# A change to a kernel

A Trainium2 kernel in raw Bass. Each change is traced through the code before it is run; then its result is given, and at the end why.

## The inputs

From the reference program:

~~~python
kernel_name = 'mk_conv_preact_d4_conv_nhwc64_99d737'
~~~

The reference program's inputs, by name, type and shape:

~~~text
x: float32 [4, 128, 64, 64]
L0_conv_W_in: float32 [256, 64]
L0_conv_conv_w: float32 [128, 4]
L0_conv_conv_b: float32 [128]
L0_conv_W_x: float32 [36, 128]
L0_conv_W_dt: float32 [128, 4]
L0_conv_b_dt: float32 [128]
L0_conv_A_log: float32 [128, 16]
L0_conv_Dp: float32 [128]
L0_conv_W_out: float32 [64, 128]
L1_conv_W_in: float32 [256, 64]
L1_conv_conv_w: float32 [128, 4]
L1_conv_conv_b: float32 [128]
L1_conv_W_x: float32 [36, 128]
L1_conv_W_dt: float32 [128, 4]
L1_conv_b_dt: float32 [128]
L1_conv_A_log: float32 [128, 16]
L1_conv_Dp: float32 [128]
L1_conv_W_out: float32 [64, 128]
L2_conv_conv_w: float32 [16, 128]
L2_conv_W1: float32 [3456, 3456]
L2_conv_b1: float32 [3456]
L2_conv_W2: float32 [3456, 3328]
L2_conv_b2: float32 [3328]
L2_conv_out_w: float32 [128, 13]
~~~

## The kernel

This version passes the check below. Parts that the changes do not touch are left out, as marked.

~~~python
import concourse.bass as bass
from concourse import mybir
from contextlib import ExitStack
fp32 = mybir.dt.float32
fp32r = mybir.dt.float32r
fp16 = mybir.dt.float16
bf16 = mybir.dt.bfloat16
ALU = mybir.AluOpType
ACT = mybir.ActivationFunctionType
AX = mybir.AxisListType
EXP_LN_TABLES = "natural_log_exp_and_others"
P = 128
B, T, N, F = 4, 128, 64, 64
PIX = N * F
G = F // 2
D = 128
S = 16
R = 4
TAPS = 4
BANK = 512
def wait(eng, sem, value):
    if isinstance(value, int) and value <= 0:
        return
    eng.wait_ge(sem, value)
# ... lines 25 to 32 left out
    def sb(self, name, shape, dt=fp32):
        return self.stack.enter_context(self.nc.sbuf_tensor(f"{self.tag}_{name}", shape, dt))
    def ps(self, name, shape, dt=fp32):
        return self.stack.enter_context(self.nc.psum_tensor(f"{self.tag}_{name}", shape, dt))
# ... lines 37 to 48 left out
            def _(sp):
                for s in self.taken:
                    sp.sem_clear(s)
        return self.stack.__exit__(*e)
def group_norm_stats(nc, sem, tag, X, C, scale_g, bias_g):
    with Memory(nc, tag) as m:
# ... lines 55 to 71 left out
        with nc.Block() as block:
# ... lines 73 to 108 left out
            def _(pe):
                pe.wait_ge(s_chain, 1)
                nc.tensor.matmul(mean_ps[:, 0:B * G], C["mean_of_pairs"][:, :], pair_sum[:, :],
                                 start=True, stop=True).then_inc(s_mean, 1)
                pe.wait_ge(s_chain, 6)
                nc.tensor.matmul(var_ps[:, 0:B * G], C["mean_of_sums"][:, :], spread[:, :],
                                 start=True, stop=True).then_inc(s_var, 1)
            @block.scalar
            def _(act):
                act.wait_ge(s_chain, 7)
                nc.scalar.activation(root[:, :], var[:, :], ACT.Sqrt).then_inc(s_root, 1)
def mamba_weights(nc, sem, tag, W, C, M):
    with Memory(nc, tag + "w") as m:
# ... lines 122 to 131 left out
        z_ps = m.ps("z_ps", [P, BANK])
        x_ps = m.ps("x_ps", [P, BANK])
# ... lines 134 to 138 left out
        s_turn = sem(f"{tag}_weights_transposed")
# ... lines 140 to 142 left out
        with nc.Block() as block:
            @block.sync
            def _(sp):
# ... lines 146 to 156 left out
            def _(act):
                act.wait_ge(s_load, 9 * 16)
                nc.scalar.activation(M["A"][:, :], M["A"][:, :], ACT.Exp).then_inc(s_exp, 1)
            @block.vector
            def _(dve):
                dve.wait_ge(s_load, 9 * 16)
                for k in range(TAPS):
                    back = TAPS - 1 - k
                    nc.vector.tensor_scalar(taps[:, back // 2, back % 2, :], w_in[:, 0, :], cw[:, k:k + 1], None,
                                            ALU.mult).then_inc(s_taps, 1)
                nc.vector.tensor_copy(taps[:, 2, 0, :], w_in[:, 1, :]).then_inc(s_taps, 1)
                nc.vector.tensor_scalar(M["neg_conv_b"][:, :], M["conv_b"][:, :], -1.0, None, ALU.mult)
                nc.vector.tensor_scalar(M["diag_Dp"][:, :], C["ident"][:, :], dp[:, 0:1], None, ALU.mult)
                dve.wait_ge(s_exp, 1)
                nc.vector.tensor_scalar(M["A"][:, :], M["A"][:, :], -1.0, None, ALU.mult)
# ... lines 172 to 180 stand in the diff
            @block.tensor
            def _(pe):
                pe.wait_ge(s_load, 9 * 16)
                pe.wait_ge(s_taps, TAPS + 1)
                ident = C["ident"]
                for k in range(2):
                    last = nc.tensor.transpose(tap_ps[:, k * D:(k + 1) * D],
                                               taps[:, k, :, :].rearrange("p c f -> p (c f)"), ident[:, :])
                last.then_inc(s_turn, 1)
                nc.tensor.transpose(z_ps[0:F, 0:D], taps[:, 2, 0, :], ident[:, :]).then_inc(s_turn, 1)
                nc.tensor.transpose(x_ps[:, 0:R + 2 * S], wx[:, :],
                                    ident[0:R + 2 * S, 0:R + 2 * S]).then_inc(s_turn, 1)
# ... lines 193 to 196 left out
def mamba_norm(nc, sem, tag, scale_g, bias_g, C, scale_c, bias_c):
    with Memory(nc, tag + "n") as m:
        rows = m.sb("rows", [1, 2, B, 2, F])
# ... lines 200 to 202 left out
        with nc.Block() as block:
            @block.vector
            def _(dve):
# ... lines 206 to 216 left out
            def _(pe):
                pe.wait_ge(s_rows, 8)
                for k in range(2):
                    for b in range(B):
                        nc.tensor.matmul(cols[:, k * B + b:k * B + b + 1],
                                         rows[0:1, k, b, :, :].rearrange("p c f -> p (c f)"),
                                         C["one"][0:1, 0:1], start=True, stop=True).then_inc(s_cols, 1)
CHUNK_N = 8
CHUNKS = B * N // CHUNK_N
# ... lines 226 to 543 stand in the diff
        def behind(c, par, s, lag):
# ... lines 545 to 557 stand in the diff
            act_unit(act, c, par, s)
            if prep:
# ... lines 560 to 607 stand in the diff
                for k in range(S):
                    act_prep(act, 0, 0, k)
                run(act, act_both)
            @block.vector
            def _(dve):
# ... lines 613 to 623 stand in the diff
                nc.gpsimd.memset(zero[:, :], 0.0).then_inc(s_edge, 1)
                for slot in range(DECAYS):
                    nc.gpsimd.memset(decay[:, slot, :].rearrange("p (q t) -> p q t", t=T)[:, :, 0:1],
                                     0.0).then_inc(s_zero, 1)
# ... lines 628 to 634 stand in the diff
ROWS = GRID * GRID * B
TOP = L // 10
OC = P // 10 + 1
HID = TOP * P + L
KT = HID // P
OUT = L * OC
WCOLS = 4 * BANK
WSLOTS = 4
ROWS_PER_BANK = 16
def top_blocks(nc, sem, tag, X, C, W, scale_g, bias_g):
    with Memory(nc, tag) as m:
# ... lines 646 to 659 left out
        xt = m.sb("xt", [P, 4, 2, P])
# ... lines 661 to 682 left out
        with Memory(nc, tag + "a") as a:
# ... lines 684 to 696 left out
            s_turn = sem(f"{tag}_choice_turned")
            s_pick = sem(f"{tag}_picker_ready")
            s_xt = sem(f"{tag}_block_turned")
# ... lines 700 to 703 left out
                def _(sp):
                    sp.dma_start(conv_w, W["conv_w"]).then_inc(s_load, 16)
                    sp.dma_start(out_w, W["out_w"]).then_inc(s_load, 16)
                    for i in range(WSLOTS):
                        load_tile(sp, i)
                @block.gpsimd
                def _(pool):
                    nc.gpsimd.memset(shift, 0.0).then_inc(s_clear, 1)
# ... lines 712 to 931 left out
    kept = {2: nc.dram_tensor(f"{tag}_kept2", (P, B * n2), fp32, kind="Internal").ap(),
            4: nc.dram_tensor(f"{tag}_kept4", (P, B * n4), fp32, kind="Internal").ap()}
# ... lines 934 to 937 left out
        for scale, n in ((4, n4), (2, n2)):
# ... lines 939 to 943 left out
        move(nc, sem, tag + "back", [(result[k][:, :, :].rearrange("p b n -> p (b n)"), kept[k]) for k in (2, 4)])
        for scale in (2, 4):
# ... lines 946 to 950 left out
        def _(sp):
            for dst, src in pairs:
                sp.dma_start(dst, src).then_inc(s, 16)
            sp.wait_ge(s, 16 * len(pairs))
def average(nc, sem, tag, X, pooled, scale_g, bias_g):
    with Memory(nc, tag + "v") as m:
        pair = m.sb("pair", [P, N * G])
# ... lines 958 to 985 left out
def attention(nc, sem, tag, C, n, small, full, small_out):
    W = min(BANK, n)
    NB = n // W
# ... lines 989 to 994 left out
    with Memory(nc, tag) as m:
# ... lines 996 to 1005 left out
        ident = m.sb("ident16", [P, P], fp16)
# ... lines 1007 to 1021 left out
        s_one = sem(f"{tag}_ones_set")
# ... lines 1023 to 1044 left out
        s_out = sem(f"{tag}_normalised")
        s_x = sem(f"{tag}_x_updated")
# ... lines 1047 to 1087 left out
            nc.tensor.transpose(t_ps[0:MT, 0:P], row_max[:, :], C["ident"][:, :]).then_inc(s_rt, 1)
# ... lines 1089 to 1147 left out
        def pe_sum(pe, block, par):
            wait(pe, s_log, block)
            if adders:
                wait(pe, s_add, (block + 1) * ADDS)
            for k in range(2):
                src = acc[k][:, par, :] if adders else e[:, k, :]
                last = nc.tensor.matmul(sum_ps[:, 0:W], ones[:, :], src, start=(k == 0), stop=(k == 1))
            last.then_inc(s_sum, 1)
# ... lines 1156 to 1207 left out
        SUM_AT, INVERSE_AT, OUT_AT, UPDATE_AT = 4, 5, 6, 7
# ... lines 1209 to 1249 left out
        with nc.Block() as block_:
            @block_.sync
            def _(sp):
                for b in range(B):
                    sp_close(sp, b)
# ... lines 1255 to 1270 left out
            def _(act):
                act.preload_act_table_set(EXP_LN_TABLES)
                act_close(act, 0)
                for b in range(B):
                    blocks(act, act_block, b)
                    act_inverse(act, (b + 1) * NB - 1, PAR)
                    if b + 1 < B:
                        act_close(act, b + 1)
            @block_.vector
            def _(dve):
                nc.vector.memset(ones[:, :], 1.0).then_inc(s_one, 1)
                nc.vector.memset(ones_row[:, :], 1.0).then_inc(s_one, 1)
                nc.vector.tensor_copy(ident[:, :], C["ident"][:, :]).then_inc(s_one, 1)
# ... lines 1284 to 1297 left out
            def _(pool):
                for b in range(B):
                    blocks(pool, pool_block, b)
                    pool_out(pool, b, NB - 1, (b + 1) * NB - 1, PAR)
def enlarge(nc, sem, tag, X, small, scale):
    w = N // scale
    half = scale // 2
    far = [(half - k - 0.5) / scale for k in range(half)]
    with Memory(nc, tag) as m:
        part = m.sb("part", [P, N * w])
# ... lines 1308 to 1310 left out
        with nc.Block() as block:
            @block.vector
            def _(dve):
# ... lines 1314 to 1327 left out
                for b in range(B):
                    src = small[:, b, :].rearrange("p (h w) -> p h w", w=w)
                    stretch(src, tall[:, :].rearrange("p (h s w) -> p h s w", s=scale, w=w),
                            part[:, 0:w * w].rearrange("p (h w) -> p h w", w=w))
                    stretch(tall[:, :].rearrange("p (h w) -> p w h", w=w),
                            wide[:, :].rearrange("p (h w s) -> p w s h", w=w, s=scale),
                            part[:, :].rearrange("p (h w) -> p w h", w=w))
                    xb = X[:, b * PIX:(b + 1) * PIX]
                    done(nc.vector.tensor_tensor(xb, xb, wide[:, :], ALU.add))
                    dve.wait_ge(s_step, n_step[0])
def constants(nc, sem, C, x, X):
# ... lines 1339 to 1369 stand in the diff
        @block.sync
        def _(sp):
            for b in range(B):
                sp.dma_start(out[b].rearrange("t n f -> t (n f)"), X[:, b * PIX:(b + 1) * PIX]).then_inc(s, 16)
            sp.wait_ge(s, B * 16)
def program(nc, ins, out):
    stack = ExitStack()
    with stack:
        def sem(name):
            return stack.enter_context(nc.semaphore(name))
        def sb(name, shape, dt=fp32):
            return stack.enter_context(nc.sbuf_tensor(name, shape, dt))
        X = sb("X", [P, B * PIX])
        C = {"ident": sb("ident", [P, P]), "mean_of_pairs": sb("mean_of_pairs", [P, P]),
             "mean_of_sums": sb("mean_of_sums", [P, P]), "one": sb("one", [P, P])}
# ... lines 1385 to 1397 stand in the diff
                    scale_c = lm.sb("scale_c", [P, CHUNKS])
                    bias_c = lm.sb("bias_c", [P, CHUNKS])
                    W = {k: ins[f"L{layer}_conv_{k}"] for k in
                         ("W_in", "conv_w", "conv_b", "W_x", "W_dt", "b_dt", "A_log", "Dp", "W_out")}
                    mamba_weights(nc, sem_l, tag, W, C, M)
                    group_norm_stats(nc, sem_l, tag + "g", X, C, scale_g, bias_g)
                    mamba_norm(nc, sem_l, tag, scale_g, bias_g, C, scale_c, bias_c)
                    mamba_layer(nc, sem_l, tag, X, C, M, scale_c, bias_c)
        group_norm_stats(nc, sem, "l2g", X, C, scale_g, bias_g)
        top_blocks(nc, sem, "l2", X, C, {k: ins[f"L2_conv_{k}"] for k in
                   ("conv_w", "W1", "b1", "W2", "b2", "out_w")}, scale_g, bias_g)
        group_norm_stats(nc, sem, "l3g", X, C, scale_g, bias_g)
# ... lines 1410 to 1424 left out
~~~

## The check

Each version is built for the chip and then run in the instruction-level simulator with its race detector on. The run must end, and the outputs must be finite and agree with the reference within bounds. A version can fail by a data race, a semaphore race, a deadlock, NaN or inf, wrong values, a read of memory that it has not written, or a refusal by the build. The simulator fills memory that was never written with NaN and refuses most reads of bytes that still belong to an earlier tile.

## Change 1, to the kernel above

~~~diff
--- before.py
+++ after.py
@@ -172,9 +172,11 @@
                 dve.wait_ge(s_turn, 5)
                 nc.vector.tensor_copy(wdt_t[:, :], dt_ps[0:R, 0:D]).then_inc(s_wdt, 1)
                 nc.vector.tensor_copy(M["w_u"][:, :], tap_ps[:, 0:2 * D])
-                nc.vector.tensor_copy(M["w_z"][:, :], z_ps[0:F, 0:D])
+                nc.vector.tensor_copy(M["w_z"][0:F, :], z_ps[0:F, 0:D])
+                nc.vector.memset(M["w_z"][F:P, :], 0.0)
                 for part in range(4):
-                    nc.vector.tensor_copy(M["w_bc"][:, part * 2 * S:(part + 1) * 2 * S], x_ps[:, R:R + 2 * S])
+                    nc.vector.tensor_copy(M["w_bc"][:, part * 2 * S:part * 2 * S + S], x_ps[:, R + part // 2 * S:R + part // 2 * S + S])
+                    nc.vector.tensor_copy(M["w_bc"][:, part * 2 * S + S:(part + 1) * 2 * S], x_ps[:, R:R + S])
                 nc.vector.tensor_copy(M["w_out"][:, :], out_ps[:, 0:F])
                 dve.wait_ge(s_fused, 1)
                 nc.vector.tensor_copy(M["w_dt"][:, :], f_ps[:, 0:D])
@@ -226,318 +228,276 @@
 COLS = CHUNK_N * F
 HALF = CHUNK_N // 2 * T
 TOK = 2 * HALF
-PARTS = 4 * 2 * S
-PREP_PE = ["turn"] + [f"{k}{h}" for h in range(2) for k in ("u", "z", "dt", "bc")]
-SHIFT = 5
+BLOCK = 2 * S
 LAG = 3
-DECAYS, DRIVES, STATES, C_ROWS, PRODUCTS = 2, 2, 2, 4, 4
-OUT_AT, ADD_AT = 12, 14
-PAIRED = (3, 15)
+PAIRS, DECAYS, STATES, C_ROWS = 2, 4, 4, 4
+C_AT = 2 * BLOCK
+GATE_AT, OUT_AT, ADD_AT = 2, 14, 15
+LOAD_AT, C_WRITE_AT = 8, 11
 def mamba_layer(nc, sem, tag, X, C, M, scale_c, bias_c):
+    c_dram = nc.dram_tensor(f"{tag}_c_rows", (2, S, TOK), fp32, kind="Internal").ap()
     with Memory(nc, tag) as m:
         xs = m.sb("xs", [P, CHUNK_N, 2, F])
-        xt = m.sb("xt", [P, 2, HALF])
-        zero = m.sb("zero", [P, CHUNK_N // 2])
-        u = m.sb("u", [P, 2, TOK])
+        xt = m.sb("xt", [P, TOK])
+        zero = m.sb("zero", [P, CHUNK_N])
+        u = m.sb("u", [P, TOK])
         dt = m.sb("dt", [P, 2, TOK])
         dtu = m.sb("dtu", [P, 2, TOK])
         sz = m.sb("sz", [P, 2, TOK])
-        bc = m.sb("bc", [PARTS, 2, TOK], bf16)
-        rest = m.sb("rest", [PARTS, HALF])
-        gu = m.sb("gu", [P, HALF])
-        gz = m.sb("gz", [P, HALF])
-        ed = m.sb("ed", [P, HALF])
-        pos = m.sb("pos", [P, HALF])
-        one_e = m.sb("one_e", [P, HALF])
-        ln_e = m.sb("ln_e", [P, HALF])
-        lost = m.sb("lost", [P, HALF])
+        bc = m.sb("bc", [P, 2, TOK], fp32r)
+        c_out = m.sb("c_out", [P, TOK])
+        gu = m.sb("gu", [P, TOK])
+        gz = m.sb("gz", [P, TOK])
+        ln_e = m.sb("ln_e", [P, TOK])
+        pos = m.sb("pos", [P, TOK])
         decay = m.sb("decay", [P, DECAYS, TOK])
-        drive = m.sb("drive", [P, DRIVES, TOK])
         state = m.sb("state", [P, STATES, TOK])
         c_row = m.sb("c_row", [P, C_ROWS, TOK])
-        hc = m.sb("hc", [P, PRODUCTS, TOK])
         yz = m.sb("yz", [P, TOK])
-        b_ps = [m.ps(f"b_ps{h}", [P, BANK]) for h in range(2)]
-        c_ps = [m.ps(f"c_ps{h}", [P, BANK]) for h in range(2)]
-        y_ps = [m.ps(f"y_ps{h}", [P, BANK]) for h in range(2)]
-        even_ps = m.ps("even_ps", [P, BANK])
-        odd_ps = m.ps("odd_ps", [P, BANK])
+        b_ps = [m.ps(f"b_ps{i}", [P, TOK]) for i in range(PAIRS)]
+        y_ps = m.ps("y_ps", [P, TOK])
+        prep_ps = m.ps("prep_ps", [P, TOK])
         s_xs = sem(f"{tag}_xs_loaded")
-        s_prep = sem(f"{tag}_prep_product")
+        s_turn = sem(f"{tag}_x_turned")
         s_edge = sem(f"{tag}_edges_cleared")
         s_xtr = sem(f"{tag}_xt_read_in")
         s_xt = sem(f"{tag}_xt_ready")
-        s_su = sem(f"{tag}_sigmoid_u")
-        s_sz = sem(f"{tag}_sigmoid_z")
+        s_pu = sem(f"{tag}_u_product")
+        s_gu = sem(f"{tag}_sigmoid_u")
         s_u = sem(f"{tag}_u_ready")
-        s_szr = sem(f"{tag}_silu_z_ready")
-        s_abs = sem(f"{tag}_dt_abs_relu_exp")
+        s_pbc = sem(f"{tag}_bc_product")
+        s_hi = sem(f"{tag}_bc_high")
+        s_cc = sem(f"{tag}_c_copied")
+        s_lo = sem(f"{tag}_bc_low")
+        s_cw = sem(f"{tag}_c_written")
+        s_pdt = sem(f"{tag}_dt_matmul")
+        s_pos = sem(f"{tag}_dt_relu")
+        s_abs = sem(f"{tag}_dt_abs_exp")
+        s_ln = sem(f"{tag}_ln_ready")
         s_one = sem(f"{tag}_one_plus_e")
-        s_ln = sem(f"{tag}_ln_ready")
         s_lost = sem(f"{tag}_lost_ready")
         s_log1p = sem(f"{tag}_log1p_ready")
         s_dt = sem(f"{tag}_dt_ready")
         s_dtu = sem(f"{tag}_dtu_ready")
-        s_hi = sem(f"{tag}_bc_high")
-        s_rest = sem(f"{tag}_bc_rest")
-        s_mid = sem(f"{tag}_bc_middle")
-        s_lo = sem(f"{tag}_bc_low")
+        s_pz = sem(f"{tag}_z_product")
+        s_gz = sem(f"{tag}_sigmoid_z")
+        s_sz = sem(f"{tag}_silu_z_ready")
         s_zero = sem(f"{tag}_starts_cleared")
         s_b = sem(f"{tag}_b_row")
-        s_c = sem(f"{tag}_c_row")
         s_decay = sem(f"{tag}_decay_ready")
         s_drive = sem(f"{tag}_drive_ready")
         s_scan = sem(f"{tag}_state_ready")
-        s_crow = sem(f"{tag}_c_copied")
+        s_crow = [sem(f"{tag}_c_row_loaded_{i}") for i in range(C_ROWS)]
         s_hc = sem(f"{tag}_hc_ready")
-        s_pair = sem(f"{tag}_pair_added")
         s_y = sem(f"{tag}_y_summed")
         s_yz = sem(f"{tag}_yz_ready")
         s_out = sem(f"{tag}_out_product")
         s_x = sem(f"{tag}_x_updated")
-        NPREP = len(PREP_PE)
         def half(h):
             return slice(h * HALF, (h + 1) * HALF)
-        def prep_at(c, name):
-            return c * NPREP + PREP_PE.index(name) + 1
-        def pairs_done(c, s):
-            return c * len(PAIRED) + PAIRED.index(s) + 1
-        def load_xs(sp, c):
-            wait(sp, s_prep, prep_at(c - 1, "turn"))
-            src = X[:, bass.ds(c * COLS, COLS)].rearrange("p (n f) -> p n f", f=F)
+        def load_xs(sp, n):
+            wait(sp, s_turn, n)
+            src = X[:, bass.ds(n * COLS, COLS)].rearrange("p (n f) -> p n f", f=F)
             sp.dma_start(xs[:, :, 0, :], src).then_inc(s_xs, 16)
             sp.dma_start(xs[1:P, :, 1, :], src[0:P - 1]).then_inc(s_xs, 16)
-        def pe_prep(pe, c, par, k):
-            ident = C["ident"]
+        def write_c(sp, n, par):
+            wait(sp, s_cc, n + 1)
+            sp.dma_start(c_dram[par], c_out[C_AT:C_AT + S, :]).then_inc(s_cw, 16)
+        def load_c(sp, c, par, s):
+            unit = c * S + s
+            if s == 0:
+                wait(sp, s_cw, 16 * (c + 1))
+            wait(sp, s_hc, unit + 1 - C_ROWS)
+            sp.dma_start(c_row[:, s % C_ROWS, :], c_dram[par, s].partition_broadcast(P)).then_inc(s_crow[s % C_ROWS], 16)
+        def pe_prep(pe, n, par, k):
             if k == 0:
-                wait(pe, s_xs, 32 * (c + 1))
-                wait(pe, s_rest, 2 * c)
-                wait(pe, s_x, c - 2)
-                for h, bank in enumerate((even_ps, odd_ps)):
-                    for j in range(CHUNK_N // 2):
-                        last = nc.tensor.transpose(bank[:, j * T:(j + 1) * T],
-                                                   xs[:, h * CHUNK_N // 2 + j, :, :].rearrange("p k f -> p (k f)"),
-                                                   ident[:, :])
-                last.then_inc(s_prep, 1)
-            for h in range(2):
-                at = k - SHIFT * h
-                if at == 1:
-                    if h == 0:
-                        wait(pe, s_xt, 2 * (c + 1))
-                    else:
-                        wait(pe, s_abs, 3 * (2 * c) + 2)
-                    src = xt[:, h, :].rearrange("p (j t) -> p j t", t=T)
-                    dst = odd_ps[:, :].rearrange("p (j t) -> p j t", t=T)
-                    for pair in range(2):
-                        back = 2 * pair
-                        last = nc.tensor.matmul(dst[:, :, back:T], M["w_u"][:, pair * D:(pair + 1) * D],
-                                                src[:, :, 0:T - back], start=(pair == 0), stop=(pair == 1))
-                    last.then_inc(s_prep, 1)
-                if at == 2:
-                    if h == 1:
-                        wait(pe, s_rest, 2 * c + 1)
-                    nc.tensor.matmul(even_ps[:, :], M["w_z"][:, :], xt[0:F, h, :],
-                                     start=True, stop=True).then_inc(s_prep, 1)
-                if at == 4:
-                    wait(pe, s_u, 2 * c + h + 1)
-                    nc.tensor.matmul(odd_ps[:, :], M["w_dt"][:, :], u[:, par, half(h)],
-                                     start=True, stop=True).then_inc(s_prep, 1)
-                if at == 5:
-                    wait(pe, s_szr, 2 * c + h + 1)
-                    nc.tensor.matmul(even_ps[:, :], M["w_bc"][:, :], u[:, par, half(h)],
-                                     start=True, stop=True).then_inc(s_prep, 1)
+                wait(pe, s_xs, 32 * (n + 1))
+                wait(pe, s_sz, n)
+                wait(pe, s_x, n - 2)
+                for j in range(CHUNK_N):
+                    last = nc.tensor.transpose(prep_ps[:, j * T:(j + 1) * T],
+                                               xs[:, j, :, :].rearrange("p k f -> p (k f)"), C["ident"][:, :])
+                last.then_inc(s_turn, 1)
+            if k in (1, 2):
+                h = k - 1
+                if h == 0:
+                    wait(pe, s_xt, n + 1)
+                src = xt[:, half(h)].rearrange("p (j t) -> p j t", t=T)
+                dst = prep_ps[:, half(h)].rearrange("p (j t) -> p j t", t=T)
+                for pair in range(2):
+                    back = 2 * pair
+                    last = nc.tensor.matmul(dst[:, :, back:T], M["w_u"][:, pair * D:(pair + 1) * D],
+                                            src[:, :, 0:T - back], start=(pair == 0), stop=(pair == 1))
+                if h == 1:
+                    last.then_inc(s_pu, 1)
+            if k == 5:
+                wait(pe, s_u, n + 1)
+                for h in range(2):
+                    last = nc.tensor.matmul(prep_ps[:, half(h)], M["w_bc"][:, :], u[:, half(h)], start=True, stop=True)
+                last.then_inc(s_pbc, 1)
+            if k == 7:
+                wait(pe, s_cc, n + 1)
+                wait(pe, s_lo, n + 1)
+                for h in range(2):
+                    last = nc.tensor.matmul(prep_ps[:, half(h)], M["w_dt"][:, :], u[:, half(h)], start=True, stop=True)
+                last.then_inc(s_pdt, 1)
+            if k == 10:
+                wait(pe, s_lost, n + 1)
+                for h in range(2):
+                    last = nc.tensor.matmul(prep_ps[:, half(h)], M["w_z"][:, :], xt[:, half(h)], start=True, stop=True)
+                last.then_inc(s_pz, 1)
         def pe_rows(pe, c, par, s):
             unit = c * S + s
             if s == 0:
-                wait(pe, s_lo, 2 * (c + 1))
+                wait(pe, s_lo, c + 1)
+            wait(pe, s_scan, unit + 1 - PAIRS)
             for h in range(2):
-                wait(pe, s_drive, 2 * unit + h - 1)
-                nc.tensor.matmul(b_ps[h][:, :], C["pick"][:, s * P:(s + 1) * P], bc[:, par, half(h)],
-                                 start=True, stop=True).then_inc(s_b, 1)
-            for h in range(2):
-                wait(pe, s_crow, 2 * unit + h - 1)
-                nc.tensor.matmul(c_ps[h][:, :], C["pick"][:, (S + s) * P:(S + s + 1) * P], bc[:, par, half(h)],
-                                 start=True, stop=True).then_inc(s_c, 1)
+                last = nc.tensor.matmul(b_ps[s % PAIRS][:, half(h)], C["pick"][:, s * P:(s + 1) * P],
+                                        bc[:, par, half(h)], start=True, stop=True)
+            last.then_inc(s_b, 1)
         def pe_sum(pe, c, par, s):
             unit = c * S + s
             if s == 0:
-                wait(pe, s_yz, 2 * c)
+                wait(pe, s_yz, c)
                 for h in range(2):
-                    nc.tensor.matmul(y_ps[h][:, :], M["diag_Dp"][:, :], u[:, par, half(h)], start=True, stop=False)
-            if s + 1 in PAIRED:
-                return
-            if s in PAIRED:
-                wait(pe, s_pair, pairs_done(c, s))
-            else:
-                wait(pe, s_hc, unit + 1)
+                    nc.tensor.matmul(y_ps[:, half(h)], M["diag_Dp"][:, :], u[:, half(h)], start=True, stop=False)
+            wait(pe, s_hc, unit + 1)
             for h in range(2):
-                nc.tensor.matmul(y_ps[h][:, :], C["ident"][:, :], hc[:, s % PRODUCTS, half(h)], start=False,
-                                 stop=(s == S - 1)).then_inc(s_y, 3 if s in PAIRED and h else 1)
+                last = nc.tensor.matmul(y_ps[:, half(h)], C["ident"][:, :], state[:, s % STATES, half(h)], start=False,
+                                        stop=(s == S - 1))
+            last.then_inc(s_y, 1)
         def pe_out(pe, c, prep):
-            wait(pe, s_yz, 2 * (c + 1))
+            wait(pe, s_yz, c + 1)
             if prep:
-                wait(pe, s_abs, 3 * 2 * (c + 3) - 1)
+                wait(pe, s_sz, c + 3)
             else:
                 wait(pe, s_x, c)
             for n in range(CHUNK_N):
-                last = nc.tensor.matmul(odd_ps[:, n * F:(n + 1) * F], yz[:, n * T:(n + 1) * T],
+                last = nc.tensor.matmul(prep_ps[:, n * F:(n + 1) * F], yz[:, n * T:(n + 1) * T],
                                         M["w_out"][:, :], start=True, stop=True)
             last.then_inc(s_out, 1)
-        def act_prep(act, c, par, k):
-            if k == 0:
-                wait(act, s_prep, prep_at(c, "turn"))
-                wait(act, s_prep, prep_at(c - 1, "z1"))
-                wait(act, s_edge, 2)
-                for h, bank in enumerate((even_ps, odd_ps)):
-                    nc.scalar.activation(xt[:, h, :], bank[:, :], ACT.Identity, scale=scale_c[:, bass.ds(c, 1)],
-                                         bias=bias_c[:, bass.ds(c, 1)]).then_inc(s_xtr, 1)
-                for h in range(2):
-                    wait(act, s_xtr, 2 * c + h + 1)
-                    first = xt[F:P, h, :].rearrange("p (j t) -> p j t", t=T)[:, :, 0]
-                    nc.scalar.activation(first, zero[F:P, :], ACT.Copy).then_inc(s_xt, 1)
-            for h in range(2):
-                n = 2 * c + h
-                at = k - SHIFT * h
-                if at == 2:
-                    wait(act, s_prep, prep_at(c, f"u{h}"))
-                    wait(act, s_u, n)
-                    nc.scalar.activation(gu[:, :], odd_ps[:, :], ACT.Exp, scale=-1.0,
-                                         bias=M["neg_conv_b"][:, 0:1]).then_inc(s_su, 1)
-                    wait(act, s_su, 3 * n + 1)
-                    nc.scalar.activation(gu[:, :], gu[:, :], ACT.Ln, bias=1.0).then_inc(s_su, 1)
-                if at == 3:
-                    wait(act, s_prep, prep_at(c, f"z{h}"))
-                    wait(act, s_szr, n)
-                    nc.scalar.activation(gz[:, :], even_ps[:, :], ACT.Exp, scale=-1.0).then_inc(s_sz, 1)
-                    wait(act, s_su, 3 * n + 2)
-                    nc.scalar.activation(gu[:, :], gu[:, :], ACT.Exp, scale=-1.0).then_inc(s_su, 1)
-                if at == 4:
-                    wait(act, s_sz, 3 * n + 1)
-                    nc.scalar.activation(gz[:, :], gz[:, :], ACT.Ln, bias=1.0).then_inc(s_sz, 1)
-                    wait(act, s_sz, 3 * n + 2)
-                    nc.scalar.activation(gz[:, :], gz[:, :], ACT.Exp, scale=-1.0).then_inc(s_sz, 1)
-                if at == 5:
-                    wait(act, s_prep, prep_at(c, f"dt{h}"))
-                    wait(act, s_lost, n)
-                    nc.scalar.activation(ed[:, :], odd_ps[:, :], ACT.Abs, bias=M["b_dt"][:, 0:1]).then_inc(s_abs, 1)
-                    wait(act, s_dt, n)
-                    nc.scalar.activation(pos[:, :], odd_ps[:, :], ACT.Relu, bias=M["b_dt"][:, 0:1]).then_inc(s_abs, 1)
-                if at == 6:
-                    wait(act, s_abs, 3 * n + 1)
-                    nc.scalar.activation(ed[:, :], ed[:, :], ACT.Exp, scale=-1.0).then_inc(s_abs, 1)
-                    wait(act, s_prep, prep_at(c, f"bc{h}"))
-                    if h == 0:
-                        wait(act, s_c, 2 * S * (c - 1))
-                    nc.scalar.activation(bc[:, par, half(h)], even_ps[:, :], ACT.Copy).then_inc(s_hi, 1)
-                if at == 7:
-                    wait(act, s_one, n + 1)
-                    wait(act, s_log1p, n)
-                    nc.scalar.activation(ln_e[:, :], one_e[:, :], ACT.Ln).then_inc(s_ln, 1)
-                if at == 8:
-                    wait(act, s_rest, n + 1)
-                    wait(act, s_hi, n + 1)
-                    nc.scalar.activation(bc[4 * S:, par, half(h)], rest[4 * S:, :], ACT.Copy).then_inc(s_mid, 1)
+        def act_prep(act, n, par, k):
+            if k == 1:
+                wait(act, s_turn, n + 1)
+                wait(act, s_pz, n)
+                if is_first(n):
+                    wait(act, s_edge, 2)
+                nc.scalar.activation(xt[:, :], prep_ps[:, :], ACT.Identity, scale=scale_c[:, bass.ds(n, 1)],
+                                     bias=bias_c[:, bass.ds(n, 1)]).then_inc(s_xtr, 1)
+                wait(act, s_xtr, n + 1)
+                first = xt[F:P, :].rearrange("p (j t) -> p j t", t=T)[:, :, 0]
+                nc.scalar.activation(first, zero[F:P, :], ACT.Copy).then_inc(s_xt, 1)
+            if k == 3:
+                wait(act, s_pu, n + 1)
+                wait(act, s_log1p, n)
+                nc.scalar.activation(gu[:, :], prep_ps[:, :], ACT.Exp, scale=-1.0,
+                                     bias=M["neg_conv_b"][:, 0:1]).then_inc(s_gu, 1)
+                wait(act, s_gu, 3 * n + 1)
+                nc.scalar.activation(gu[:, :], gu[:, :], ACT.Ln, bias=1.0).then_inc(s_gu, 1)
+            if k == 4:
+                wait(act, s_gu, 3 * n + 2)
+                nc.scalar.activation(gu[:, :], gu[:, :], ACT.Exp, scale=-1.0).then_inc(s_gu, 1)
+            if k == 6:
+                wait(act, s_pbc, n + 1)
+                wait(act, s_b, S * (n - 1))
+                nc.scalar.activation(bc[:, par, :], prep_ps[:, :], ACT.Copy).then_inc(s_hi, 1)
+                wait(act, s_cw, 16 * n)
+                nc.scalar.activation(c_out[C_AT:C_AT + BLOCK, :], prep_ps[C_AT:C_AT + BLOCK, :],
+                                     ACT.Copy).then_inc(s_cc, 1)
+            if k == 8:
+                wait(act, s_pdt, n + 1)
+                wait(act, s_dt, n)
+                nc.scalar.activation(pos[:, :], prep_ps[:, :], ACT.Relu, bias=M["b_dt"][:, 0:1]).then_inc(s_pos, 1)
+                wait(act, s_pos, n + 1)
+                nc.scalar.activation(prep_ps[:, :], prep_ps[:, :], ACT.Abs, bias=M["b_dt"][:, 0:1]).then_inc(s_abs, 1)
+                wait(act, s_abs, 2 * n + 1)
+                nc.scalar.activation(prep_ps[:, :], prep_ps[:, :], ACT.Exp, scale=-1.0).then_inc(s_abs, 1)
+            if k == 9:
+                wait(act, s_abs, 2 * n + 2)
+                nc.scalar.activation(ln_e[:, :], prep_ps[:, :], ACT.Ln, bias=1.0).then_inc(s_ln, 1)
+            if k == 11:
+                wait(act, s_pz, n + 1)
+                wait(act, s_sz, n)
+                nc.scalar.activation(gz[:, :], prep_ps[:, :], ACT.Exp, scale=-1.0).then_inc(s_gz, 1)
+                wait(act, s_gz, 3 * n + 1)
+                nc.scalar.activation(gz[:, :], gz[:, :], ACT.Ln, bias=1.0).then_inc(s_gz, 1)
+            if k == 12:
+                wait(act, s_gz, 3 * n + 2)
+                nc.scalar.activation(gz[:, :], gz[:, :], ACT.Exp, scale=-1.0).then_inc(s_gz, 1)
         def act_unit(act, c, par, s):
             unit = c * S + s
             if s == 0:
-                wait(act, s_dt, 2 * (c + 1))
-                wait(act, s_zero, 2)
+                wait(act, s_dt, c + 1)
+                if is_first(c):
+                    wait(act, s_zero, DECAYS)
             wait(act, s_scan, unit + 1 - DECAYS)
             seq = lambda a: a.rearrange("p (q t) -> p q t", t=T)[:, :, 1:T]
             nc.scalar.activation(seq(decay[:, s % DECAYS, :]), seq(dt[:, par, :]), ACT.Exp,
                                  scale=M["A"][:, s:s + 1]).then_inc(s_decay, 1)
-            for h in range(2):
-                wait(act, s_c, 2 * unit + h + 1)
-                if h == 0:
-                    wait(act, s_hc, unit + 1 - C_ROWS)
-                nc.scalar.activation(c_row[:, s % C_ROWS, half(h)], c_ps[h][:, :], ACT.Copy).then_inc(s_crow, 1)
-        def dve_prep(dve, c, par, k):
-            for h in range(2):
-                n = 2 * c + h
-                at = k - SHIFT * h
-                if at == 3:
-                    wait(dve, s_su, 3 * n + 3)
-                    if h == 0:
-                        wait(dve, s_y, 2 * (S * (c - 2) + 1))
-                        wait(dve, s_dtu, 2 * (c - 1))
-                    nc.vector.scalar_tensor_tensor(u[:, par, half(h)], odd_ps[:, :], M["conv_b"][:, 0:1],
-                                                   gu[:, :], ALU.add, ALU.mult).then_inc(s_u, 1)
-                if at == 4:
-                    wait(dve, s_sz, 3 * n + 3)
-                    if h == 0:
-                        wait(dve, s_yz, 2 * (c - 1))
-                    nc.vector.tensor_tensor(sz[:, par, half(h)], even_ps[:, :], gz[:, :], ALU.mult).then_inc(s_szr, 1)
-                if at == 6:
-                    wait(dve, s_abs, 3 * n + 3)
-                    wait(dve, s_ln, n)
-                    wait(dve, s_lost, n)
-                    nc.vector.tensor_scalar(one_e[:, :], ed[:, :], 1.0, None, ALU.add).then_inc(s_one, 1)
-                    wait(dve, s_hi, n + 1)
-                    wait(dve, s_lo, n)
-                    nc.vector.tensor_tensor(rest[4 * S:, :], even_ps[4 * S:, :],
-                                            bc[4 * S:, par, half(h)], ALU.subtract).then_inc(s_rest, 1)
-                    wait(dve, s_one, n + 1)
-                    wait(dve, s_log1p, n)
-                    nc.vector.scalar_tensor_tensor(lost[:, :], one_e[:, :], -1.0, ed[:, :],
-                                                   ALU.add, ALU.subtract).then_inc(s_lost, 1)
-                if at == 8:
-                    wait(dve, s_mid, n + 1)
-                    nc.vector.tensor_tensor(bc[6 * S:, par, half(h)], rest[6 * S:, :],
-                                            bc[6 * S:, par, half(h)], ALU.subtract).then_inc(s_lo, 1)
+        def dve_prep(dve, n, par, k):
+            if k == 4:
+                wait(dve, s_gu, 3 * n + 3)
+                wait(dve, s_y, S * (n - 1) + 1)
+                wait(dve, s_dtu, n)
+                nc.vector.scalar_tensor_tensor(u[:, :], prep_ps[:, :], M["conv_b"][:, 0:1],
+                                               gu[:, :], ALU.add, ALU.mult).then_inc(s_u, 1)
+            if k == 7:
+                wait(dve, s_cc, n + 1)
+                wait(dve, s_hi, n + 1)
+                nc.vector.tensor_tensor(bc[BLOCK:2 * BLOCK, par, :], prep_ps[BLOCK:2 * BLOCK, :],
+                                        bc[BLOCK:2 * BLOCK, par, :], ALU.subtract).then_inc(s_lo, 1)
+            if k == 9:
+                wait(dve, s_ln, n + 1)
+                nc.vector.tensor_scalar(gu[:, :], prep_ps[:, :], 1.0, None, ALU.add).then_inc(s_one, 1)
+            if k == 10:
+                wait(dve, s_one, n + 1)
+                nc.vector.scalar_tensor_tensor(gu[:, :], gu[:, :], -1.0, prep_ps[:, :],
+                                               ALU.add, ALU.subtract).then_inc(s_lost, 1)
+            if k == 13:
+                wait(dve, s_gz, 3 * n + 3)
+                nc.vector.tensor_tensor(sz[:, par, :], prep_ps[:, :], gz[:, :], ALU.mult).then_inc(s_sz, 1)
         def dve_drive(dve, c, par, s):
             unit = c * S + s
             if s == 0:
-                wait(dve, s_dtu, 2 * (c + 1))
-            wait(dve, s_scan, unit + 1 - DRIVES)
-            for h in range(2):
-                wait(dve, s_b, 2 * unit + h + 1)
-                nc.vector.tensor_tensor(drive[:, s % DRIVES, half(h)], dtu[:, par, half(h)], b_ps[h][:, :],
-                                        ALU.mult).then_inc(s_drive, 1)
+                wait(dve, s_dtu, c + 1)
+            wait(dve, s_b, unit + 1)
+            nc.vector.tensor_tensor(b_ps[s % PAIRS][:, :], dtu[:, par, :], b_ps[s % PAIRS][:, :],
+                                    ALU.mult).then_inc(s_drive, 1)
         def dve_scan(dve, c, par, s):
             unit = c * S + s
             wait(dve, s_decay, unit + 1)
-            wait(dve, s_drive, 2 * unit + 2)
-            wait(dve, s_hc, unit + 1 - STATES)
-            nc.vector.tensor_tensor_scan(state[:, s % STATES, :], decay[:, s % DECAYS, :], drive[:, s % DRIVES, :], 0.0,
+            wait(dve, s_drive, unit + 1)
+            wait(dve, s_y, unit + 1 - STATES)
+            nc.vector.tensor_tensor_scan(state[:, s % STATES, :], decay[:, s % DECAYS, :], b_ps[s % PAIRS][:, :], 0.0,
                                          ALU.mult, ALU.add).then_inc(s_scan, 1)
-        def dve_pair(dve, c, s):
-            wait(dve, s_hc, c * S + s + 1)
-            nc.vector.tensor_tensor(hc[:, s % PRODUCTS, :], hc[:, (s - 1) % PRODUCTS, :], hc[:, s % PRODUCTS, :],
-                                    ALU.add).then_inc(s_pair, 1)
         def dve_gate(dve, c, par):
-            for h in range(2):
-                wait(dve, s_y, 2 * S * c + 2 * (S - 1) + h + 1)
-                wait(dve, s_out, c)
-                nc.vector.tensor_tensor(yz[:, half(h)], sz[:, par, half(h)], y_ps[h][:, :],
-                                        ALU.mult).then_inc(s_yz, 1)
+            wait(dve, s_y, S * (c + 1))
+            wait(dve, s_out, c)
+            nc.vector.tensor_tensor(yz[:, :], sz[:, par, :], y_ps[:, :], ALU.mult).then_inc(s_yz, 1)
         def dve_add(dve, c):
             wait(dve, s_out, c + 1)
-            nc.vector.tensor_tensor(X[:, bass.ds(c * COLS, COLS)], X[:, bass.ds(c * COLS, COLS)], odd_ps[:, :],
+            nc.vector.tensor_tensor(X[:, bass.ds(c * COLS, COLS)], X[:, bass.ds(c * COLS, COLS)], prep_ps[:, 0:COLS],
                                     ALU.add).then_inc(s_x, 1)
-        def pool_prep(pool, c, par, k):
-            for h in range(2):
-                n = 2 * c + h
-                at = k - SHIFT * h
-                if at == 8:
-                    wait(pool, s_ln, n + 1)
-                    wait(pool, s_lost, n + 1)
-                    nc.gpsimd.tensor_tensor(ln_e[:, :], ln_e[:, :], lost[:, :], ALU.subtract).then_inc(s_log1p, 1)
-                    wait(pool, s_log1p, n + 1)
-                    if h == 0:
-                        wait(pool, s_decay, S * (c - 1))
-                        wait(pool, s_drive, 2 * S * (c - 1))
-                    nc.gpsimd.tensor_tensor(dt[:, par, half(h)], ln_e[:, :], pos[:, :], ALU.add).then_inc(s_dt, 1)
-                if at == 9:
-                    wait(pool, s_dt, n + 1)
-                    wait(pool, s_u, n + 1)
-                    nc.gpsimd.tensor_tensor(dtu[:, par, half(h)], dt[:, par, half(h)], u[:, par, half(h)],
-                                            ALU.mult).then_inc(s_dtu, 1)
+        def pool_prep(pool, n, par, k):
+            if k == 11:
+                wait(pool, s_ln, n + 1)
+                wait(pool, s_lost, n + 1)
+                nc.gpsimd.tensor_tensor(ln_e[:, :], ln_e[:, :], gu[:, :], ALU.subtract).then_inc(s_log1p, 1)
+            if k == 12:
+                wait(pool, s_log1p, n + 1)
+                wait(pool, s_pos, n + 1)
+                wait(pool, s_decay, S * (n - 1))
+                nc.gpsimd.tensor_tensor(dt[:, par, :], ln_e[:, :], pos[:, :], ALU.add).then_inc(s_dt, 1)
+            if k == 13:
+                wait(pool, s_dt, n + 1)
+                wait(pool, s_u, n + 1)
+                wait(pool, s_drive, S * (n - 1))
+                nc.gpsimd.tensor_tensor(dtu[:, par, :], dt[:, par, :], u[:, :], ALU.mult).then_inc(s_dtu, 1)
         def pool_product(pool, c, par, s):
             unit = c * S + s
             wait(pool, s_scan, unit + 1)
-            wait(pool, s_crow, 2 * unit + 2)
-            wait(pool, s_y, 2 * (unit + 1 - PRODUCTS))
-            nc.gpsimd.tensor_tensor(hc[:, s % PRODUCTS, :], state[:, s % STATES, :], c_row[:, s % C_ROWS, :],
+            wait(pool, s_crow[s % C_ROWS], 16 * (c * S // C_ROWS + s // C_ROWS + 1))
+            nc.gpsimd.tensor_tensor(state[:, s % STATES, :], state[:, s % STATES, :], c_row[:, s % C_ROWS, :],
                                     ALU.mult).then_inc(s_hc, 1)
         def is_first(c):
             return isinstance(c, int) and c == 0
@@ -545,13 +505,19 @@
             if s >= lag:
                 return c, par, s - lag
             return None if is_first(c) else (c - 1, 1 - par, S + s - lag)
+        def sp_unit(sp, c, par, s, prep):
+            load_c(sp, c, par, s)
+            if s == LOAD_AT and prep and not (isinstance(c, int) and c + 2 >= CHUNKS):
+                load_xs(sp, c + 2)
+            if s == C_WRITE_AT and prep:
+                write_c(sp, c + 1, 1 - par)
         def pe_unit(pe, c, par, s, prep):
             pe_rows(pe, c, par, s)
-            if prep:
-                pe_prep(pe, c + 1, 1 - par, s)
             late = behind(c, par, s, LAG)
             if late:
                 pe_sum(pe, *late)
+            if prep:
+                pe_prep(pe, c + 1, 1 - par, s)
             if s == OUT_AT and not is_first(c):
                 pe_out(pe, c - 1, prep)
         def act_both(act, c, par, s, prep):
@@ -560,48 +526,52 @@
                 act_prep(act, c + 1, 1 - par, s)
         def dve_unit(dve, c, par, s, prep):
             dve_drive(dve, c, par, s)
-            dve_scan(dve, c, par, s)
-            pair = behind(c, par, s, 2)
-            if pair and pair[2] in PAIRED:
-                dve_pair(dve, pair[0], pair[2])
-            if s == LAG - 1 and not is_first(c):
+            if s == GATE_AT and not is_first(c):
                 dve_gate(dve, c - 1, 1 - par)
             if prep:
                 dve_prep(dve, c + 1, 1 - par, s)
             if s == ADD_AT and not is_first(c):
                 dve_add(dve, c - 1)
+            dve_scan(dve, c, par, s)
         def pool_unit(pool, c, par, s, prep):
-            if prep:
-                pool_prep(pool, c + 1, 1 - par, s)
             late = behind(c, par, s, 1)
             if late:
                 pool_product(pool, *late)
+            if prep:
+                pool_prep(pool, c + 1, 1 - par, s)
+        FIRST, LAST = 3, CHUNKS - 1
         def run(eng, unit_step):
             def chunk(c, par, prep=True):
                 for s in range(S):
                     unit_step(eng, c, par, s, prep)
-            chunk(0, 0)
-            with eng.Fori(0, (CHUNKS - 2) // 2) as i:
-                chunk(2 * i + 1, 1)
-                chunk(2 * i + 2, 0)
-            chunk(CHUNKS - 1, 1, False)
-        last = CHUNKS - 1
+            for c in range(FIRST):
+                chunk(c, c % 2)
+            with eng.Fori(0, (LAST - FIRST) // 2) as i:
+                chunk(2 * i + FIRST, FIRST % 2)
+                chunk(2 * i + FIRST + 1, 1 - FIRST % 2)
+            chunk(LAST, LAST % 2, False)
         with nc.Block() as block:
             @block.sync
             def _(sp):
                 sp.wait_ge(s_edge, 1)
                 load_xs(sp, 0)
-                with sp.Fori(0, CHUNKS - 1) as i:
-                    load_xs(sp, i + 1)
+                load_xs(sp, 1)
+                write_c(sp, 0, 0)
+                for c in range(CHUNKS):
+                    for k in range(S):
+                        sp_unit(sp, c, c % 2, k, c < LAST)
                 sp.wait_ge(s_xs, 32 * CHUNKS)
+                sp.wait_ge(s_cw, 16 * CHUNKS)
+                for i in range(C_ROWS):
+                    sp.wait_ge(s_crow[i], 16 * CHUNKS * S // C_ROWS)
             @block.tensor
             def _(pe):
                 for k in range(S):
                     pe_prep(pe, 0, 0, k)
                 run(pe, pe_unit)
                 for s in range(S - LAG, S):
-                    pe_sum(pe, last, 1, s)
-                pe_out(pe, last, False)
+                    pe_sum(pe, LAST, LAST % 2, s)
+                pe_out(pe, LAST, False)
             @block.scalar
             def _(act):
                 act.preload_act_table_set(EXP_LN_TABLES)
@@ -613,11 +583,8 @@
                 for k in range(S):
                     dve_prep(dve, 0, 0, k)
                 run(dve, dve_unit)
-                for s in (S - 2, S - 1):
-                    if s in PAIRED:
-                        dve_pair(dve, last, s)
-                dve_gate(dve, last, 1)
-                dve_add(dve, last)
+                dve_gate(dve, LAST, LAST % 2)
+                dve_add(dve, LAST)
             @block.gpsimd
             def _(pool):
                 nc.gpsimd.memset(xs[0:1, :, 1, :], 0.0).then_inc(s_edge, 1)
@@ -628,7 +595,7 @@
                 for k in range(S):
                     pool_prep(pool, 0, 0, k)
                 run(pool, pool_unit)
-                pool_product(pool, last, 1, S - 1)
+                pool_product(pool, LAST, LAST % 2, S - 1)
 GRID = 4
 SIDE = N // GRID
 L = SIDE * SIDE
@@ -1339,31 +1306,35 @@
     s_set = sem("constants_set")
     s_done = sem("constants_done")
     s_x = sem("x_loaded")
-    with nc.Block() as block:
-        @block.sync
-        def _(sp):
-            for b in range(B):
-                sp.dma_start(X[:, b * PIX:(b + 1) * PIX], x[b].rearrange("t n f -> t (n f)")).then_inc(s_x, 16)
-            sp.wait_ge(s_x, B * 16)
-        @block.vector
-        def _(dve):
-            nc.vector.memset(C["mean_of_pairs"][:, :], 1.0 / (2 * P))
-            nc.vector.memset(C["mean_of_sums"][:, :], 1.0 / (P * 2 * N))
-            nc.vector.memset(C["one"][:, :], 1.0)
-        @block.gpsimd
-        def _(pool):
-            nc.gpsimd.memset(C["ident"][:, :], 0.0).then_inc(s_set, 1)
-            nc.gpsimd.memset(C["pick"][:, :], 0.0).then_inc(s_set, 1)
-            pool.wait_ge(s_set, 2)
-            nc.gpsimd.affine_select(out=C["ident"][:, :], in_=C["ident"][:, :], compare_op=ALU.not_equal, fill=1.0,
-                                    base=0, pattern=[[-1, P]], channel_multiplier=1).then_inc(s_done, 1)
-            rows = C["pick"][:, :].rearrange("k (s m) -> k s m", m=P)
-            for at, part in enumerate((0, 2, 3)):
-                if at:
-                    pool.wait_ge(s_done, at + 1)
-                nc.gpsimd.affine_select(out=rows, in_=rows, compare_op=ALU.not_equal, fill=1.0,
-                                        base=-2 * S * part, pattern=[[-1, 2 * S], [0, P]],
-                                        channel_multiplier=1).then_inc(s_done, 1)
+    with Memory(nc, "constants") as m:
+        pick = m.sb("pick", [P, S * P])
+        with nc.Block() as block:
+            @block.sync
+            def _(sp):
+                for b in range(B):
+                    sp.dma_start(X[:, b * PIX:(b + 1) * PIX], x[b].rearrange("t n f -> t (n f)")).then_inc(s_x, 16)
+                sp.wait_ge(s_x, B * 16)
+            @block.vector
+            def _(dve):
+                nc.vector.memset(C["mean_of_pairs"][:, :], 1.0 / (2 * P))
+                nc.vector.memset(C["mean_of_sums"][:, :], 1.0 / (P * 2 * N))
+                nc.vector.memset(C["one"][:, :], 1.0)
+                dve.wait_ge(s_done, 3)
+                nc.vector.tensor_copy(C["pick"][:, :], pick[:, :])
+            @block.gpsimd
+            def _(pool):
+                nc.gpsimd.memset(C["ident"][:, :], 0.0).then_inc(s_set, 1)
+                nc.gpsimd.memset(pick[:, :], 0.0).then_inc(s_set, 1)
+                pool.wait_ge(s_set, 2)
+                nc.gpsimd.affine_select(out=C["ident"][:, :], in_=C["ident"][:, :], compare_op=ALU.not_equal, fill=1.0,
+                                        base=0, pattern=[[-1, P]], channel_multiplier=1).then_inc(s_done, 1)
+                rows = pick[:, :].rearrange("k (s m) -> k s m", m=P)
+                for part in range(2):
+                    if part:
+                        pool.wait_ge(s_done, part + 1)
+                    nc.gpsimd.affine_select(out=rows, in_=rows, compare_op=ALU.not_equal, fill=1.0,
+                                            base=-BLOCK * part, pattern=[[-1, S], [0, P]],
+                                            channel_multiplier=1).then_inc(s_done, 1)
 def store_x(nc, sem, X, out):
     s = sem("x_stored")
     with nc.Block() as block:
@@ -1385,13 +1356,13 @@
         scale_g = sb("scale_g", [P, B * G])
         bias_g = sb("bias_g", [P, B * G])
         with Memory(nc, "mamba") as m:
-            C["pick"] = m.sb("pick", [PARTS, 2 * S * P], bf16)
+            C["pick"] = m.sb("pick", [P, S * P], fp32r)
             constants(nc, sem, C, ins["x"], X)
             for layer in range(2):
                 tag = f"l{layer}"
                 with Memory(nc, tag + "m") as lm, Semaphores(nc) as sem_l:
-                    M = {"w_u": lm.sb("w_u", [P, 2 * D]), "w_z": lm.sb("w_z", [F, D]), "w_dt": lm.sb("w_dt", [P, D]),
-                         "w_bc": lm.sb("w_bc", [P, PARTS]), "w_out": lm.sb("w_out", [P, F]),
+                    M = {"w_u": lm.sb("w_u", [P, 2 * D]), "w_z": lm.sb("w_z", [P, D]), "w_dt": lm.sb("w_dt", [P, D]),
+                         "w_bc": lm.sb("w_bc", [P, 4 * BLOCK]), "w_out": lm.sb("w_out", [P, F]),
                          "diag_Dp": lm.sb("diag_Dp", [P, D]), "A": lm.sb("A", [P, S]),
                          "conv_b": lm.sb("conv_b", [P, 1]), "neg_conv_b": lm.sb("neg_conv_b", [P, 1]),
                          "b_dt": lm.sb("b_dt", [P, 1])}
~~~

### Trace

1. Hunks in order.
 - mamba_weights: `w_z` is filled in two row ranges, `w_bc` in half-blocks.
 - mamba_layer constants, buffers and semaphores: `xt`, `u`, `gu` and `yz` become single buffers of TOK=1024. `bc` becomes fp32r. `c_out` and the DRAM `c_rows` are new. PSUM becomes `b_ps` x2, `y_ps` and `prep_ps`.
 - Bodies: prep is one pass per chunk, state and `b_ps` are updated in place, and C rows come by DMA through `s_crow[4]`.
 - Unit order, `run` with FIRST=3 and LAST=31, unrolled sync code, tails.
 - constants: fp32 `pick`, then a copy to fp32r.
 - program: shapes of `pick`, `w_z`, `w_bc`.

2. Do the weights still mean the same? `x_ps[:, R + part // 2 * S:...]` gives B for parts 0 and 1, C for parts 2 and 3; the second half of each block is B. So product rows 0:16 and 32:48 are B, and 64:80 is C. All 128 columns of `w_bc` are written. `w_z` rows 64:128 are zeroed, so K=128 against all of `xt` adds only zeros, provided `xt` is finite. `xt` is fully written by the Identity activation and the zero column.

3. Does `pick` choose high plus low? The condition is p - 32*part - s == 0, for parts 0 and 1, so column block s has ones at rows s and 32+s. The `s_done` counts are ident 1, part 0 makes 2, part 1 makes 3. Part 1 waits for 2, and the vector copy `dve.wait_ge(s_done, 3)` follows all. In `bc`, row 32+s is B minus its rounded value, so the sum restores B. Other rows are finite, times zero.

4. Space. `b_ps` takes 4 banks, `y_ps` 2 and `prep_ps` 2: exactly 8, and each matmul writes within one 512-column half, one bank. SBUF for the layer: 4096+4096+32+4096+24576+8192+4096+16384+49152+4096 = 118,816 bytes. With X 65,536, pick 8,192 and about 7 KiB of others, the total is near 195 KiB, well under 208.

5. Operand legality. Each vector instruction has one PSUM tensor input: drive (`dtu`, `b_ps`), scan (`decay`, `b_ps`), gate (`sz`, `y_ps`), lost (`gu`, `prep_ps`). The Trainium skill's PSUM page forbids two. PSUM writes by scalar and vector are fp32. Pool touches only `ln_e`, `gu`, `pos`, `dt`, `u`, `state`, `c_row`, all SBUF.

6. Is `prep_ps` ever touched by two engines at once? For chunk n: turn (waits `s_sz` n and `s_x` n-2), ACT xt, PE u after `s_xt`, ACT gu after `s_pu`, DVE u after `s_gu` 3n+3, PE bc after `s_u`, ACT bc and c_out after `s_pbc`, DVE low after `s_cc`, PE dt after `s_lo`. Then ACT relu, abs, exp and ln, each behind the earlier count, DVE one after `s_ln`, lost after `s_one`, PE z after `s_lost`, ACT gz after `s_pz`, DVE sz after `s_gz`. A single chain.

7. `pe_out(c-1)` joins that chain at s=14: it waits `s_sz` (c-1)+3 = c+2, the count that z of prep c+1 raises. At c=1 that is 3, for preps 0, 1, 2. Its add raises `s_x` to c. The next turn, n=c+2, waits `s_x` n-2 = c. This closes. At c=31 without prep it waits `s_x` 30, while `s_sz` 32 was met already at chunk 30. The last call waits `s_x` 31, the add of chunk 30 at s=15.

8. Is single `u` overwritten early? Readers are bc, dt, dtu and the diagonal. The writer waits `s_dtu` n (so dt and, by PE order, bc are past) and `s_y` 16(n-1)+1, which the first sum of chunk n-1 raises after the diagonal matmuls. Both are closed. `gu` is rewritten only after `s_log1p` n.

9. Does that wait hang? DVE unit (c,4) needs sum(c,0), in PE unit 3 before prep. It needs `s_hc` for (c,0), from Pool unit 1, and `s_yz` c, from the gate in DVE unit 2. The gate needs sum(c-1,15), in PE unit 2 after rows(c,2), which needs scan(c,0). DVE has already done scans 0 and 1. No cycle. Scan(c,4) needs sum(c,0) too, already met; scan(c,3) needs sum(c-1,15).

10. Other same-unit meetings: PE prep 7 waits DVE prep 7, whose drive 7 uses rows issued earlier in PE unit 7; DVE prep 7 needs ACT 6, which waits scan 2. PE prep 10 with DVE prep 10 behaves alike. Drive(s) waits rows(s), which wait for scan s-2. Each dependence points back.

11. In-place rows. `b_ps[s%2]`: rows, drive after `s_b`, scan after `s_drive`, next rows after `s_scan` unit-1, which is scan of unit-2. `state[s%4]`: scan, Pool product, sum; reuse waits `s_y` unit-3, the sum of unit-4. `decay` slot reuse waits the scan of unit-4; start zeros are covered by `s_zero` 4 at c=0.

12. DMA of C. `c_out` for n is rewritten after `s_cw` 16n, so one write is in flight. Reads wait `s_cw` 16(c+1). `c_dram[par]` is rewritten for c+1 at s=11 of c. Could reads of chunk c-1 still run? At s=3 the queue waited `s_hc` 16c, and those products waited for `s_crow`. Closed.

13. `s_crow` per slot: a load for unit waits the product of unit-4, which waited the previous 16 on that slot. The value 16*(4c + s//4 + 1) matches; the final total is 2048 each. The DMA page's warning about two DMAs sharing a semaphore does not apply, since one per slot is in flight. The two `s_xs` loads of a chunk are awaited as a full 32, and the next pair waits the turn.

14. Loop bounds. Chunks 0 to 2 are static, then 14 trips give c=3..30 with parities 1 and 0, then 31. The sync queue: loads 0 and 1, write 0, then load c+2 at s=8 up to 31, and write c+1 at s=11 up to 31. Load 1 waits turn 0, load c+2 waits turn c+1. Write c+1 waits ACT k=6 of chunk c, which needs C rows of at most unit 7, already issued.

15. Double buffers: `bc[par]` waits `s_b` 16(n-1), `dt[par]` waits `s_decay`, `dtu[par]` waits `s_drive`, same bound. `sz[par]` follows its gate: the `s_y` wait at k=4 implies `s_yz`. `yz` waits `s_out`. Closed. Tails: Pool does product 15, PE sums 13 to 15, DVE gate and add of 31.

16. Arithmetic: `ln_e` less `gu`, where gu=(1+e)-1-e, plus the relu equals the old formula. B has high plus low, and C is now exact fp32 through DRAM.

17. No fault met. The forecast is a pass. The riskiest access is the rewrite of single `u` under the diagonal matmul, closed by `wait(dve, s_y, S * (n - 1) + 1)`. A remaining doubt is the builder's handling of the symbolic `c * S // C_ROWS`, on which the printed lines show nothing wrong.

Verdict before the run: it passes the check (chance of passing: 84 in 100).

### Result

The version passed the check. It also gave the right result on a Trainium2 chip.

## Why change 1 passed

A near version deadlocked:

~~~text
DeadlockException: Deadlock detected!
simulate(): machine quiescent with 5 timeline(s) still parked — deadlock:
  Core 0: DVE waits for PL, PL waits for DVE.
  The program has branches, so an instruction said to be still to come may never run.
  Core 0: DVE is stuck at I-3860 (EventSemaphore, just before kernel.py:464): l0_dtu_ready (Sem137) is 30 and must be >= 31. PL I-4571 (TensorTensor, kernel.py:495) would add 1, but comes 33 instructions after I-4520, where PL is stuck.
[cut]
~~~

From that version to this one:

~~~diff
--- before.py
+++ after.py
@@ -547,8 +547,7 @@
             for c in range(FIRST):
                 chunk(c, c % 2)
-            with eng.Fori(0, (CHUNKS - 2 - FIRST) // 2) as i:
+            with eng.Fori(0, (LAST - FIRST) // 2) as i:
                 chunk(2 * i + FIRST, FIRST % 2)
                 chunk(2 * i + FIRST + 1, 1 - FIRST % 2)
-            chunk(LAST - 1, 1 - LAST % 2)
             chunk(LAST, LAST % 2, False)
         with nc.Block() as block:
~~~

The loop bounds of `run` are where this could most easily have broken. Each `chunk` call with `prep` builds prep c+1, and `dve_drive` opens chunk c with `wait(dve, s_dtu, c + 1)`, so every c from 0 to 31 must be visited once. `CHUNKS = B * N // CHUNK_N` gives 32, so `FIRST, LAST` are 3 and 31. `eng.Fori(0, (LAST - FIRST) // 2)` makes 14 trips, c = 3 to 30, and `chunk(LAST, LAST % 2, False)` is 31.

In the near version `(CHUNKS - 2 - FIRST) // 2` is 27 // 2 = 13 trips, c = 3 to 28; then `chunk(LAST - 1, ...)` is 30 and the last is 31. Chunk 29 never runs, so prep 30 is missing and only preps 0 to 29 have raised `s_dtu`. Chunk 30 asks for 31.

The message says exactly that: `l0_dtu_ready` "is 30 and must be >= 31". The Pool multiply said to add the next 1 is likely that of prep 31, made inside chunk 30. Pool in turn waits for DVE; what it waits on is cut from the message. The deciding rule comes from the code: waits carry absolute counts, so a skipped chunk leaves its successor's count unreachable.

The trace in hindsight. No step that the verdict rests on is false. Two lists slip: step 1 says that `yz` becomes a single buffer, but `yz = m.sb("yz", [P, TOK])` is unchanged, and step 5 says that Pool touches only seven buffers, but Pool also writes `dtu` and clears `xs`, `zero` and `decay`, all of them in SBUF. Step 14 decided it: its 14 trips, c = 3..30, then 31, are the count the near version got wrong. Steps 6 to 13 and 15 close the shared `prep_ps`, the single `u`, the in-place rows, the C rows and the double buffers with matching waits. The pass settles the doubt in step 17 about the symbolic `c * S // C_ROWS`: the build accepted it and the values agreed. No step rested on left-out lines.

To carry over. When a loop is re-split into static chunks, paired trips and a tail, list the chunk numbers that each part visits: with waits on absolute counts, one chunk lost to a floor division stalls the next.
